# State-space mixer block followed by a ternary-weight gated feed-forward block

A Trainium2 kernel in raw Bass, and a series of changes to it. Each change is traced through the code, then its result is given.

`stage_a` walks `NB` blocks of 512 tokens in slots. It projects the input with weights split into high and low fp16 halves, applies the convolution and its gating, runs a chunked state-space scan per head, and then does the output projection, the residual and a normalisation into `x1_dram`. In the same slots it reduces the feed-forward weights to ternary values in `tern_dram`. `stage_b` reads both back and computes the gated feed-forward block with a second residual and normalisation. The input and output projections of `stage_a` share three rotating PSUM banks, `ring`, guarded by `big_full` and `big_free`, and many SBUF buffers have two halves. Explicit semaphore counts per step, head and chunk order the five engine queues and the transfers.

## The inputs

The reference program's inputs, by name, type and shape:

~~~text
L0_attn_u: float32 [2, 2048, 512]
L0_attn_W_in: float32 [2184, 512]
L0_attn_conv_w: float32 [1152, 4]
L0_attn_conv_b: float32 [1152]
L0_attn_dt_bias: float32 [8]
L0_attn_A_log: float32 [8]
L0_attn_D: float32 [8]
L0_attn_norm_w: float32 [1024]
L0_attn_W_out: float32 [512, 1024]
L0_ffn_W_up: float32 [2048, 512]
L0_ffn_W_gate: float32 [2048, 512]
L0_ffn_W_down: float32 [512, 2048]
~~~

## The kernel

This version passes the check below. Parts that the changes do not touch are left out, as marked.

~~~python
from contextlib import ExitStack
import concourse.bass as bass
from concourse import mybir
F32 = mybir.dt.float32
F16 = mybir.dt.float16
ALU = mybir.AluOpType
ACT = mybir.ActivationFunctionType
AX = mybir.AxisListType
P = 128
D = 512
NB = 8
T = 512
C = T // P
H = 8
N = 64
KD = D // P
QC = H + 1
KF = 16
COL_CB = 2 * H * P
COL_DT = COL_CB + 2 * N
WCOL = COL_DT + H
FW = KF * D
QW = FW // NB // 2
SU = 16.0
SW = 64.0
SY = 64.0
SX = 64.0
INV = 1.0 / (SU * SW)
XS = SY / (2.0 * SU * SW)
EPS = 1e-5
EPS_Q = 1e-8
ULP = 2.0 ** -23
BIG = 3
TILES = 2 * H + 1
SLOTS = 10
CB_AT = 7
DT_V = 9
PIECES = [(COL_CB, 2 * N + H)] + [(c0, 512) for c0 in range(0, COL_CB, 512)]
N_IN, N_ABS = len(PIECES), 12
def wait(eng, sem, value):
    if isinstance(value, int) and value <= 0:
        return
    eng.wait_ge(sem, value)
def wait_apart(eng, sem, value, passed):
    wait(eng, sem, value)
    if not isinstance(value, int):
        eng.sem_inc(passed, 1)
def is_at(t, value):
    return isinstance(t, int) and t == value
def tile_bank(n, j):
    if is_at(n, 0):
        return j % BIG, j // BIG
    return (j - C) % BIG, n * 7 + (j - C) // BIG
def tile_count(n, j):
    return j + 1 if is_at(n, 0) else n * 21 + (j - C + 1)
def abs_engine(i):
    return (1, i // 4 + 1) if i % 4 == 3 else (0, i - i // 4 + 1)
def abs_done(h):
    return h if h < 4 else min(2 * h - 3, N_ABS - 2)
def tile_of_conv(i):
    return 2 * i if i <= CB_AT else 2 * CB_AT + 1
def tile_of_z(h):
    return 2 * h + 1 if h < CB_AT else TILES - 1
def tile_column(j):
    return j * P if j < 2 * CB_AT else COL_CB if j == 2 * CB_AT else (j - 1) * P
def conv_weights(i):
    return i if i < CB_AT else H if i == CB_AT else CB_AT
def silu_count(n, i):
    return n * 10 + (i + 1 if i < CB_AT else i + 2)
def chunk_bank(n, c):
    g = 2 * TILES + c - (TILES if is_at(n, NB - 1) else 0)
    return g % BIG, n * 7 + g // BIG
def chunk_count(n, c):
    return n * 21 + (2 * TILES + c + 1 - (TILES if is_at(n, NB - 1) else 0))
def build(nc, a, out):
    with ExitStack() as ctx:
        keep = {
            "cum_dram": nc.dram_tensor("cum_dram", [2, C, H, P], F32, kind="Internal").ap(),
            "tern_dram": nc.dram_tensor("tern_dram", [3, NB, P, 2 * QW], F16, kind="Internal").ap(),
            "x1_dram": nc.dram_tensor("x1_dram", [NB, C, P, D], F32, kind="Internal").ap(),
            "weights": ctx.enter_context(nc.sbuf_tensor("weights", [P, 2 * KD * WCOL], F16)),
            "ident": ctx.enter_context(nc.sbuf_tensor("ident", [P, P], F32)),
            "ffn_scale": ctx.enter_context(nc.sbuf_tensor("ffn_scale", [P, 3], F32)),
            "exponent": ctx.enter_context(nc.sbuf_tensor("exponent", [P, C], F32)),
            "raw": ctx.enter_context(nc.sbuf_tensor("raw", [P, 2, 2048], F32)),
            "xin_in": ctx.enter_context(nc.semaphore("xin_in")),
            "tern_in": [ctx.enter_context(nc.semaphore(f"tern_in{w}")) for w in range(3)],
        }
        keep["passed"] = {e: ctx.enter_context(nc.semaphore(f"passed_{e}")) for e in ("sp", "pe", "pool", "dve")}
        stage_a(nc, a, keep)
        stage_b(nc, keep, out)
def stage_a(nc, a, keep):
# ... lines 93 to 95 left out
    with ExitStack() as ctx:
        def sb(name, shape, dt=F32):
            return ctx.enter_context(nc.sbuf_tensor(name, shape, dt))
        def sem(name):
            return ctx.enter_context(nc.semaphore(name))
        def bank(name):
            return ctx.enter_context(nc.psum_tensor(name, [P, 512], F32))
# ... lines 103 to 165 left out
        cum_t = sb("cum_t", [C * H, P])
        stats = sb("stats", [P, 2, 6])
        mv = sb("mv", [P, 2, 2])
        var_e = sb("var_e", [P, 2])
        rstd = sb("rstd", [P, 2])
        ms = sb("ms", [P, C])
        rms = sb("rms", [P, C])
        ring = [bank(f"ring{k}") for k in range(BIG)]
        p_turn, p_st, p_y, p_misc, p_ssq = (bank(x) for x in ("p_turn", "p_st", "p_y", "p_misc", "p_ssq"))
        consts_in = sem("consts_in")
        raw_in = [sem(f"raw_in{k}") for k in range(2)]
        abs_in = [sem(f"abs_in{k}") for k in range(4)]
        rawq_in = [sem(f"rawq_in{k}") for k in range(2)]
        u_in = sem("u_in")
        utok_in = [sem(f"utok_in{k}") for k in range(2)]
        cumt_out = sem("cumt_out")
        cumb_in = [sem(f"cumb_in{h}") for h in range(H)]
        x1_out = [sem(f"x1_out{k}") for k in range(2)]
        tern_out = [sem(f"tern_out{k}") for k in range(2)]
        made = sem("made")
        consts_ok = sem("consts_ok")
        a_exp = sem("a_exp")
        w_hi_ok = sem("w_hi_ok")
        w_lo_ok = sem("w_lo_ok")
        wout_in = sem("wout_in")
        wout_ok = sem("wout_ok")
        abs_ok = [sem(f"abs_ok{k}") for k in range(2)]
        abs_col_ok = sem("abs_col_ok")
# ... lines 194 to 199 left out
        big_full = sem("big_full")
        big_free = [sem(f"big_free{k}") for k in range(BIG)]
        halo_ok = sem("halo_ok")
        tap_ok = sem("tap_ok")
# ... lines 204 to 232 left out
        rms_ok = sem("rms_ok")
        stat_ok = sem("stat_ok")
        mv_ok = sem("mv_ok")
        var_ok = sem("var_ok")
        rstd_ok = sem("rstd_ok")
        x1_ok = sem("x1_ok")
        def raw_piece(m):
            w = PIECES[m][1]
            return raw[:, m % 2, 0:KD * w].rearrange("p (k e) -> p k e", k=KD)
        def gated_parts(n):
            return (last_hi, last_lo) if is_at(n, NB - 1) else (y_hi, y_lo)
        def late_chunk(t, s):
            return s // 2 if is_at(t, NB - 1) and s % 2 == 1 and 0 < s < 2 * C else None
        def raw_arrived(m):
            return raw_in[m % 2], 16 * (m // 2 + 1)
        def abs_buffer(i):
            return wide[:, i % 4, :] if i % 4 < 2 else raw[:, i % 4 - 2, :]
        def run_steps(eng, step):
            step(0, 0)
            with eng.Fori(0, (NB - 2) // 2) as i:
                step(i * 2 + 1, 1)
                step(i * 2 + 2, 0)
            step(NB - 1, 1)
            step(NB, 0)
        block = ctx.enter_context(nc.Block())
        @block.sync
        def _(sp):
            def load_raw(m):
                if m >= 2:
                    sp.wait_ge(w_hi_ok, m - 1)
                    sp.wait_ge(w_lo_ok, m - 1)
                c0, w = PIECES[m]
                sp.dma_start(raw_piece(m), a["w_in"][:, :, c0:c0 + w]).then_inc(raw_in[m % 2], 16)
            def load_abs(i):
                if i >= 4:
                    k, count = abs_engine(i - 4)
                    sp.wait_ge(abs_ok[k], count)
                elif i >= 2:
                    sp.wait_ge(w_lo_ok, N_IN)
                    sp.wait_ge(w_hi_ok, N_IN)
                sp.dma_start(abs_buffer(i).rearrange("p (n q) -> p n q", n=2),
                             a["w_ffn"][i // 4, 2 * (i % 4):2 * (i % 4) + 2].rearrange("n p q -> p n q")).then_inc(abs_in[i % 4], 16)
            def store_cum(n, par):
                wait_apart(sp, misc_free, n * 3 + 2, passed["sp"])
                sp.dma_start(cum_dram[par].rearrange("c h p -> (c h) p"), cum_t[:, :]).then_inc(cumt_out, 16)
                sp.wait_ge(cumt_out, n * 16 + 16)
            def load_cum(n, par, h):
                wait_apart(sp, seg_ok, n * H + (h + 1 - H), passed["sp"])
                wait_apart(sp, grow_ok, n * H + (h + 1 - H), passed["sp"])
                src = cum_dram[par, :, h, :].rearrange("(o c) p -> o c p", o=1).broadcast_to([P, C, P])
                sp.dma_start(cum_b[:, h, :, :], src).then_inc(cumb_in[h], 16)
            def store_x1(n, c):
                wait_apart(sp, x1_ok, n * C + (c + 1), passed["sp"])
                sp.dma_start(x1_dram[n, c], res[:, c % 2, :]).then_inc(x1_out[c % 2], 16)
            def load_utok(n, c):
                wait_apart(sp, stat_ok, n * C + (c - 1), passed["sp"])
                sp.dma_start(u_tok[:, c % 2, :], a["u_tok"][n, c]).then_inc(utok_in[c % 2], 16)
            load_raw(0)
            sp.dma_start(u_raw, a["u_t"][0]).then_inc(u_in, 16)
            load_raw(1)
            for dst, src in ((conv_w[:, :, :], a["conv_w"]), (conv_b[:, :], a["conv_b"]), (norm_w[:, :], a["norm_w"])):
                sp.dma_start(dst, src).then_inc(consts_in, 16)
            for dst, src in ((dt_bias, a["dt_bias"]), (a_log, a["a_log"]), (d_skip, a["d_skip"])):
                sp.dma_start(dst[:, :], src.rearrange("(o h) -> o h", o=1).broadcast_to([P, H])).then_inc(consts_in, 16)
            load_raw(2)
            load_abs(0)
            load_raw(3)
            load_abs(1)
            load_raw(4)
            sp.dma_start(cum_b[:, :, :, :].rearrange("p h c t -> p (h c t)"), a["w_out"]).then_inc(wout_in, 16)
            for i in range(2, N_ABS):
                load_abs(i)
            store_cum(0, 0)
            sp.wait_ge(wout_ok, 3)
            for h in range(H):
                load_cum(0, 0, h)
            k, count = abs_engine(N_ABS - 3)
            sp.wait_ge(abs_ok[k], count)
            def step(t, par):
                for s in range(SLOTS):
                    if s == 0 and not (is_at(t, NB) or is_at(t, NB - 1)):
                        wait_apart(sp, silu_ok, t * 10 + 10, passed["sp"])
                        sp.dma_start(u_raw, a["u_t"][t + 1]).then_inc(u_in, 16)
                    late = late_chunk(t, s - 1)
                    if late is not None:
                        if late < 2:
                            load_utok(t - 1, late + 2)
                        store_x1(t - 1, late)
                    if s == 0 and not (is_at(t, 0) or is_at(t, NB - 1)):
                        load_utok(t - 1, 2)
                        load_utok(t - 1, 3)
                        store_x1(t - 1, 0)
                        store_x1(t - 1, 1)
                    if s == 1 and not (is_at(t, 0) or is_at(t, NB - 1)):
                        store_x1(t - 1, 2)
                        store_x1(t - 1, 3)
                    if is_at(t, NB):
                        continue
                    if s == (8 if is_at(t, NB - 1) else 2):
                        load_utok(t, 0)
                        load_utok(t, 1)
                    if s <= 5:
                        wait_apart(sp, tern_ok, t * 6 + (s - 1), passed["sp"])
                        sp.dma_start(raw_q[:, s % 2, :],
                                     a["w_ffn"][s // 2, t, :, (s % 2) * QW:(s % 2 + 1) * QW]).then_inc(rawq_in[s % 2], 16)
                    if 3 <= s <= 8:
                        k = s - 3
                        wait_apart(sp, tern_ok, t * 6 + (k + 1), passed["sp"])
                        sp.dma_start(tern_dram[k // 2, t, :, (k % 2) * QW:(k % 2 + 1) * QW],
                                     tern[:, k % 2, :]).then_inc(tern_out[k % 2], 16)
                    if is_at(t, NB - 1):
                        if s == 9:
                            sp.wait_ge(big_full, chunk_count(NB - 2, C - 1))
                            sp.dma_start(raw[:, 0, :].rearrange("p (c d) -> p c d", c=C),
                                         x1_dram[0].rearrange("c p d -> p c d")).then_inc(keep["xin_in"], 16)
                            sp.wait_ge(big_full, tile_count(NB - 1, TILES - 1))
                            for k in range(2):
# ... lines 350 to 353 left out
                        continue
                    if s == 7:
                        store_cum(t + 1, 1 - par)
                        for h in range(7):
                            load_cum(t + 1, 1 - par, h)
                    if s == 8:
                        load_cum(t + 1, 1 - par, 7)
            run_steps(sp, step)
            for k in range(2):
                sp.wait_ge(x1_out[k], 16 * NB * C // 2)
                sp.wait_ge(tern_out[k], 16 * NB * 3)
        @block.tensor
        def _(pe):
            def dt_proj(n):
                pe.wait_ge(u_lo_ok, n + 1)
                if is_at(n, 0):
                    pe.wait_ge(w_lo_ok, 1)
                wait(pe, misc_free, n * 3)
                for c in range(C):
# ... lines 373 to 383 left out
                pe.matmul(p_misc[:, C * H:2 * C * H], ones[:, :], flat, start=True, stop=True).then_inc(misc_full, 1)
            def cum_turn(n, par):
                pe.wait_ge(misc_free, n * 3 + 1)
                pe.transpose(p_misc[0:C * H, 0:P], cum[:, par, :, :].rearrange("p c h -> p (c h)"),
                             ident[:, :]).then_inc(misc_full, 1)
            def tile(n, j):
                b, used = tile_bank(n, j)
                wait(pe, big_free[b], used)
                col = tile_column(j)
                if is_at(n, 0) and col % 512 == 0 and col < COL_CB:
                    pe.wait_ge(w_lo_ok, col // 512 + 2)
                i = 0
                for k in range(KD):
                    for us, ws in ((u_hi, 0), (u_lo, 0), (u_hi, 1)):
                        mm = pe.matmul(ring[b][:, :], w_in[:, ws, k, col:col + P], us[:, k * T:(k + 1) * T],
                                       start=(i == 0), stop=(i == 3 * KD - 1))
                        i += 1
                mm.then_inc(big_full, 1)
            def chunk_out(n, c, heads=range(H)):
                b, used = chunk_bank(n, c)
                if 0 in heads:
                    pe.wait_ge(big_free[b], used)
                if c == 0:
                    if is_at(n, 0):
                        pe.wait_ge(wout_ok, 3)
                hi, lo = gated_parts(n)
                for h in heads:
                    if c == 0 and (h == 0 or h >= H - 2):
                        pe.wait_ge(ylo_ok, n * H + max(h + 1, H - 2))
                    for ys, ws in ((hi, 0), (hi, 1), (lo, 0)):
                        mm = pe.matmul(ring[b][:, :], ys[:, h, c * P:(c + 1) * P], w_out[:, ws, h, :],
                                       start=(h == 0 and ys is hi and ws == 0),
                                       stop=(h == H - 1 and ys is lo))
                if H - 1 in heads:
                    mm.then_inc(big_full, 1)
            def cb(t):
                pe.wait_ge(silu_ok, silu_count(t, CB_AT))
                pe.wait_ge(misc_free, t * 3 + 2)
                for c in range(C):
                    mm = pe.matmul(p_misc[:, c * P:(c + 1) * P], b_ch[:, c * P:(c + 1) * P],
                                   c_ch[:, c * P:(c + 1) * P], start=True, stop=True)
                mm.then_inc(misc_full, 1)
            def turn_b(t):
                wait_apart(pe, turn_free, t * 9, passed["pe"])
                for c in range(C):
                    mm = pe.transpose(p_turn[:, c * N:(c + 1) * N], b_ch[:, c * P:(c + 1) * P], ident[0:N, 0:N])
                mm.then_inc(turn_full, 1)
            def turn_x(t, h):
                pe.wait_ge(turn_free, t * 9 + (h + 1))
                if h == 1:
                    pe.wait_ge(silu_ok, silu_count(t, QC - 1))
                for c in range(C):
                    mm = pe.transpose(p_turn[:, c * P:(c + 1) * P], x_ch[:, h, c * P:(c + 1) * P], ident[:, :])
                mm.then_inc(turn_full, 1)
# ... lines 438 to 455 left out
            def sum_squares(n):
                pe.wait_ge(sqsum_ok, n * (H - 1) + (H - 1))
                wait(pe, ms_ok, n)
                for c in range(C):
                    mm = pe.matmul(p_ssq[:, c:c + 1], sq_sum[:, c * P:(c + 1) * P], ones[:, 0:1], start=True, stop=True)
                mm.then_inc(ssq_full, 1)
# ... lines 462 to 469 left out
            def step(t, par):
                for s in range(SLOTS):
                    if is_at(t, NB - 1):
                        if s < 2 * C:
                            chunk_out(t - 1, s // 2, range(0, H // 2) if s % 2 == 0 else range(H // 2, H))
                    elif s <= 1 and not is_at(t, 0):
                        chunk_out(t - 1, 2 * s)
                    if s == (1 if is_at(t, NB - 1) else 0) and not is_at(t, 0):
                        sum_squares(t - 1)
                    if s == 0 and not is_at(t, NB):
                        cb(t)
                        turn_b(t)
                        turn_x(t, 0)
                    if s <= 1 and not (is_at(t, 0) or is_at(t, NB - 1)):
                        chunk_out(t - 1, 2 * s + 1)
                    if is_at(t, NB):
                        continue
                    more = not is_at(t, NB - 1)
                    if s == 2 and more:
                        dt_proj(t + 1)
                    if s >= 2 and more:
                        tile(t + 1, tile_of_conv(s - 2 if s < 9 else QC - 1))
                        tile(t + 1, tile_of_z(s - 2))
                    if s == 8 and more:
                        tile(t + 1, tile_of_conv(CB_AT))
                    if s == 5 and more:
                        cum_proj(t + 1)
# ... lines 497 to 509 left out
        def _(act):
            def w_hi(m):
                act.wait_ge(*raw_arrived(m))
                c0, w = PIECES[m]
                act.activation(w_in[:, 0, :, c0:c0 + w], raw_piece(m), ACT.Copy, scale=SW).then_inc(w_hi_ok, 1)
            def abs_piece(i):
                if abs_engine(i)[0] != 0:
# ... lines 517 to 525 left out
            def conv_in(n, par, i):
# ... lines 527 to 532 left out
                wait(act, tap_ok, v * 3 - 3)
                wait(act, silu_ok, silu_count(n, i - 2))
                act.activation(pre[:, buf, 3:3 + T], ring[b][:, :], ACT.Copy, scale=INV)
                act.activation(acc[:, buf, :], ring[b][:, :], ACT.Identity, bias=tap_bias[:, q:q + 1],
                               scale=tap3[:, q:q + 1]).then_inc(big_free[b], 1)
            def conv_tanh(n, par, i):
                v = n * QC + i
                buf = (par + i) % 2
                act.wait_ge(tap_ok, v * 3 + 3)
                act.activation(th[:, buf, :], acc[:, buf, :], ACT.Tanh,
                               scale=1.0 if i == CB_AT else 1.0 / XS).then_inc(th_ok, 1)
            def z_tanh(n, h):
                b, _ = tile_bank(n, tile_of_z(h))
                act.wait_ge(big_full, tile_count(n, tile_of_z(h)))
                if h >= 2:
                    b2, used2 = tile_bank(n, tile_of_z(h - 2))
                    act.wait_ge(big_free[b2], used2 + 1)
                act.activation(thz[:, h % 2, :], ring[b][:, :], ACT.Tanh, scale=0.5 * INV).then_inc(thz_ok, 1)
            def dt_exp(n):
                act.wait_ge(dt_v, n * DT_V + 2)
                act.activation(dt_e[:, :, :], dt_n[:, :, :], ACT.Exp).then_inc(dt_a, 1)
            def dt_ln(n):
                act.wait_ge(dt_v, n * DT_V + 3)
                act.activation(dt_l[:, :, :], dt_w[:, :, :], ACT.Ln).then_inc(dt_a, 1)
            def decay(n, par):
                act.wait_ge(misc_free, n * 3 + 1)
                act.activation(dec[:, par, :, :], darg[:, :, :], ACT.Exp).then_inc(dec_ok, 1)
# ... lines 560 to 594 left out
            for h in range(H):
# ... lines 596 to 610 left out
                if h == 4:
                    act.wait_ge(wout_ok, 1)
                    act.activation(w_out[:, 0, :, :].rearrange("p h d -> p (h d)"),
                                   cum_b[:, :, :, :].rearrange("p h c t -> p (h c t)"), ACT.Copy).then_inc(wout_ok, 1)
                while done < abs_done(h):
                    abs_piece(done)
# ... lines 617 to 646 left out
        def _(pool):
# ... lines 648 to 661 left out
            for h in range(H):
                ins = pool.tensor_scalar(cum_b[:, h, :, :], cum_b[:, h, :, :], norm_s[:, h:h + 1], None, ALU.mult)
            ins.then_inc(wout_ok, 1)
            rows = cum_b[:, :, :, :].rearrange("p h c t -> p (h c t)")
            w_out_hi, w_out_lo = (w_out[:, k, :, :].rearrange("p h d -> p (h d)") for k in range(2))
            pool.wait_ge(wout_ok, 2)
            pool.tensor_tensor(w_out_lo, rows, w_out_hi, ALU.subtract).then_inc(wout_ok, 1)
            def rms_root(n):
                pool.wait_ge(ms_ok, n + 1)
                pool.tensor_tensor(rms[:, :], ms[:, :], exponent[:, :], ALU.pow).then_inc(rms_ok, 1)
            def norm_root(n, c):
                pool.wait_ge(var_ok, n * C + (c + 1))
                pool.tensor_tensor(rstd[:, c % 2:c % 2 + 1], var_e[:, c % 2:c % 2 + 1], exponent[:, 0:1],
                                   ALU.pow).then_inc(rstd_ok, 1)
# ... lines 676 to 682 left out
            def state0(t, par, h):
                wait_apart(pool, y_full, t * H + (h - 1), passed["pool"])
                pool.tensor_copy(st[0:N, h % 2, 0, :], carry[:, par, h, :]).then_inc(st0_ok, 1)
            def c_decay(t, h):
                pool.wait_ge(grow_ok, t * H + (h + 1))
                pool.tensor_tensor(c_dec[0:N, h % 2, :, :], grow[:, h % 2, :, :],
                                   c_ch[:, :].rearrange("n (c p) -> n c p", c=C), ALU.mult).then_inc(cdec_ok, 1)
# ... lines 690 to 694 left out
            def y_low(t, h):
                wait_apart(pool, yhi_ok, t * H + (h + 1), passed["pool"])
                hi, lo = gated_parts(t)
                pool.tensor_tensor(lo[:, h, :], yg[:, :], hi[:, h, :], ALU.subtract).then_inc(ylo_ok, 1)
            def add_squares(t, h):
                pool.wait_ge(sq_ok, t * H + (h + 1))
                wait(pool, sqsum_ok, t * (H - 1) + (h - 1))
                pool.tensor_tensor(sq_sum[:, :], sq_sum[:, :], sq[:, :], ALU.add).then_inc(sqsum_ok, 1)
            def step(t, par):
                for s in range(SLOTS):
# ... lines 705 to 726 left out
        def _(dve):
            def w_lo(m):
                dve.wait_ge(w_hi_ok, m + 1)
                c0, w = PIECES[m]
                dve.scalar_tensor_tensor(w_in[:, 1, :, c0:c0 + w], raw_piece(m), SW, w_in[:, 0, :, c0:c0 + w],
                                         ALU.mult, ALU.subtract).then_inc(w_lo_ok, 1)
            def abs_piece(i):
                if abs_engine(i)[0] != 1:
# ... lines 735 to 738 left out
            def split_u(n):
                dve.wait_ge(u_hi_ok, n + 1)
                dve.scalar_tensor_tensor(u_lo[:, :], u_raw, SU, u_hi[:, :], ALU.mult,
                                         ALU.subtract).then_inc(u_lo_ok, 1)
            def conv(n, par, i):
# ... lines 744 to 746 left out
                buf = (par + i) % 2
                dve.wait_ge(big_free[b], used + 1)
                dve.tensor_copy(pre[:, buf, 0:3], halo[:, par, q, :]).then_inc(halo_ok, 1)
                dve.wait_ge(halo_ok, v + 1)
                dve.tensor_copy(halo[:, par, q, :], pre[:, buf, T:T + 3])
                for k in range(3):
# ... lines 753 to 755 left out
                    dve.scalar_tensor_tensor(acc[:, buf, :], pre[:, buf, tap:tap + T], taps[:, q, tap:tap + 1],
                                             acc[:, buf, :], ALU.mult, ALU.add).then_inc(tap_ok, 1)
            def silu(n, par, i):
                q = conv_weights(i)
# ... lines 760 to 762 left out
                if q < H:
                    dve.scalar_tensor_tensor(x_ch[:, q, :], th[:, buf, :], 1.0, acc[:, buf, :], ALU.add,
                                             ALU.mult).then_inc(silu_ok, 1)
                    return
                wait(dve, cdec_ok, n * H)
                dve.scalar_tensor_tensor(c_ch[:, :], th[0:N, buf, :], 1.0, acc[0:N, buf, :], ALU.add,
                                         ALU.mult).then_inc(silu_ok, 1)
                dve.scalar_tensor_tensor(b_ch[:, :], th[N:P, buf, :], 1.0, acc[N:P, buf, :], ALU.add,
                                         ALU.mult).then_inc(silu_ok, 1)
            def z_gate(n, h):
                b, used = tile_bank(n, tile_of_z(h))
                dve.wait_ge(thz_ok, n * H + (h + 1))
                wait(dve, yg_ok, n * H + (h + 1 - H))
                dve.scalar_tensor_tensor(z_ch[:, h, :], thz[:, h % 2, :], 1.0, ring[b][:, :], ALU.add,
                                         ALU.mult).then_inc(big_free[b], 1)
            def dt_first(n):
                base = n * DT_V
                dve.wait_ge(misc_full, n * 4 + 1)
                dve.scalar_tensor_tensor(dt_x[:, :, :], p_misc[:, 0:C * H].rearrange("p (c h) -> p c h", c=C), INV,
                                         dt_bias[:, :].unsqueeze(1).broadcast_to([P, C, H]), ALU.mult,
                                         ALU.add).then_inc(dt_v, 1)
                dve.wait_ge(dt_v, base + 1)
                dve.scalar_tensor_tensor(dt_n[:, :, :], dt_x[:, :, :], -1.0, dt_x[:, :, :], ALU.mult,
                                         ALU.min).then_inc(dt_v, 1)
            def dt_second(n):
                base = n * DT_V
                dve.wait_ge(dt_a, n * 2 + 1)
                dve.tensor_scalar(dt_w[:, :, :], dt_e[:, :, :], 1.0, 1.0 + ULP, ALU.add, ALU.max).then_inc(dt_v, 1)
                dve.wait_ge(dt_v, base + 3)
                dve.tensor_scalar(dt_m[:, :, :], dt_w[:, :, :], -1.0, None, ALU.add).then_inc(dt_v, 1)
                dve.wait_ge(dt_v, base + 4)
                dve.reciprocal(dt_r[:, :, :], dt_m[:, :, :]).then_inc(dt_v, 1)
            def dt_third(n, par):
# ... lines 796 to 802 left out
                dve.scalar_tensor_tensor(dts[:, par, :, :], dt_x[:, :, :], 0.0, dt_s[:, :, :], ALU.max,
                                         ALU.add).then_inc(dt_v, 1)
                dve.wait_ge(dt_v, base + 8)
                dve.tensor_tensor(da[:, :, :], dts[:, par, :, :], a_neg[:, :].unsqueeze(1).broadcast_to([P, C, H]),
# ... lines 807 to 814 left out
            def cum_turned(n):
                dve.wait_ge(misc_full, n * 4 + 3)
                wait(dve, cumt_out, n * 16)
                dve.tensor_copy(cum_t[:, :], p_misc[0:C * H, 0:P]).then_inc(misc_free, 1)
            def cb_read(t):
                dve.wait_ge(misc_full, t * 4 + 4)
                dve.tensor_tensor(cb_mask[:, :, :], p_misc[:, :].rearrange("p (c s) -> p c s", c=C),
                                  tri[:, :].unsqueeze(1).broadcast_to([P, C, P]), ALU.mult).then_inc(misc_free, 1)
# ... lines 823 to 836 left out
            def state_update(t, par, h, c):
                if c == 0:
                    dve.wait_ge(st_full, t * H + (h + 1))
                    dve.wait_ge(grow_ok, t * H + (h + 1))
                    dve.wait_ge(st0_ok, t * H + (h + 1))
                else:
                    dve.wait_ge(st_ok, t * 32 + (h * 4 + c))
                dst = st[0:N, h % 2, c + 1, :] if c < C - 1 else carry[:, par, h, :]
                dve.scalar_tensor_tensor(dst, st[0:N, h % 2, c, :], grow[:, h % 2, c, P - 1:P],
                                         p_st[0:N, c * P:(c + 1) * P], ALU.mult, ALU.add).then_inc(st_ok, 1)
            def skip(t, h):
                dve.wait_ge(y_full, t * H + (h + 1))
                wait(dve, yg_ok, t * H + h)
                dve.scalar_tensor_tensor(y_ch[:, :], x_ch[:, h, :], d_skip[:, h:h + 1], p_y[:, :],
                                         ALU.mult, ALU.add).then_inc(y_ok, 1)
            def mean_square(n):
                k = (SY * SW) ** 2
                dve.wait_ge(ssq_full, n + 1)
                dve.tensor_scalar(ms[:, :], p_ssq[:, 0:C], k / (H * P), k * EPS, ALU.mult, ALU.add).then_inc(ms_ok, 1)
            def residual(n, c):
                b, used = chunk_bank(n, c)
                dve.wait_ge(big_full, chunk_count(n, c))
                if c == 0:
                    dve.wait_ge(rms_ok, n + 1)
                dve.wait_ge(utok_in[c % 2], n * 32 + 16 * (c // 2 + 1))
                wait(dve, x1_out[c % 2], n * 32 + 16 * (c // 2))
                dve.scalar_tensor_tensor(res[:, c % 2, :], ring[b][:, :], rms[:, c:c + 1], u_tok[:, c % 2, :],
                                         ALU.mult, ALU.add).then_inc(big_free[b], 1)
                dve.wait_ge(big_free[b], used + 1)
                dve.bn_stats(stats[:, c % 2, :], res[:, c % 2, :]).then_inc(stat_ok, 1)
                wait_apart(dve, stat_ok, n * C + (c + 1), passed["dve"])
                dve.bn_aggr(mv[:, c % 2, :], stats[:, c % 2, :]).then_inc(mv_ok, 1)
                dve.wait_ge(mv_ok, n * C + (c + 1))
                dve.tensor_scalar(var_e[:, c % 2:c % 2 + 1], mv[:, c % 2, 1:2], EPS, None, ALU.add).then_inc(var_ok, 1)
            def normalise(n, c):
                dve.wait_ge(rstd_ok, n * C + (c + 1))
                dve.tensor_scalar(res[:, c % 2, :], res[:, c % 2, :], mv[:, c % 2, 0:1], rstd[:, c % 2:c % 2 + 1],
                                  ALU.subtract, ALU.mult).then_inc(x1_ok, 1)
            def quantise(t, k):
                w, half = k // 2, k % 2
                dve.wait_ge(rawq_in[half], t * 48 + 16 * (k // 2 + 1))
                dve.tensor_scalar(tneg[:, half, :], raw_q[:, half, :], nthr[:, w:w + 1], -1.0, ALU.is_ge,
                                  ALU.add).then_inc(tneg_ok, 1)
                dve.wait_ge(tneg_ok, t * 6 + (k + 1))
                wait(dve, tern_out[half], t * 48 + 16 * (k // 2))
                dve.scalar_tensor_tensor(tern[:, half, :], raw_q[:, half, :], thr[:, w:w + 1], tneg[:, half, :],
                                         ALU.is_gt, ALU.add).then_inc(tern_ok, 1)
            dve.memset(ones[:, :], 1.0)
            dve.memset(halo[:, :, :, :], 0.0)
# ... lines 886 to 921 left out
            def ffn_scales():
                for k, count in (abs_engine(N_ABS - 2), abs_engine(N_ABS - 1)):
                    dve.wait_ge(abs_ok[k], count)
                dve.tensor_reduce(abs_col[:, :], abs_sum[:, :, :], AX.X, ALU.add).then_inc(abs_col_ok, 1)
                dve.wait_ge(abs_full, 1)
                dve.tensor_scalar(ffn_scale[:, :], p_ssq[:, 0:3], 1.0 / (FW * P), EPS_Q, ALU.mult, ALU.add).then_inc(scale_ok, 1)
                dve.wait_ge(scale_ok, 1)
                dve.tensor_scalar(thr[:, :], ffn_scale[:, :], 0.5, None, ALU.mult).then_inc(scale_ok, 1)
# ... lines 930 to 1007 left out
def stage_b(nc, keep, out):
# ... lines 1009 to 1011 left out
    with ExitStack() as ctx:
        def sb(name, shape, dt=F32):
            return ctx.enter_context(nc.sbuf_tensor(name, shape, dt))
        def sem(name):
            return ctx.enter_context(nc.semaphore(name))
        def bank(name):
            return ctx.enter_context(nc.psum_tensor(name, [P, 512], F32))
# ... lines 1019 to 1060 left out
        def run_steps(eng, step):
            step(0, 0)
            step(1, 1)
            with eng.Fori(0, (NB - 4) // 2) as i:
                step(i * 2 + 2, 0)
                step(i * 2 + 3, 1)
            step(NB - 2, 0)
            step(NB - 1, 1)
        def has_up(t):
            return not is_at(t, NB - 1)
        def has_turn(t):
            return not (is_at(t, NB - 1) or is_at(t, NB - 2))
        block = ctx.enter_context(nc.Block())
        @block.sync
        def _(sp):
            def load_x(n):
                wait_apart(sp, px_full, n * KD, passed["sp"])
                sp.dma_start(x_in[:, :, :], x1_dram[n].rearrange("c p d -> p c d")).then_inc(xin_in, 16)
            def load_res(n, c):
                wait_apart(sp, res_ok, n * C + (c - 1), passed["sp"])
                sp.dma_start(x_res[:, c % 2, :], x1_dram[n, c]).then_inc(xres_in[c % 2], 16)
            def store(n, c):
                wait_apart(sp, y_ok, n * C + (c + 1), passed["sp"])
                sp.dma_start(out[n, c], y[:, c % 2, :]).then_inc(y_out[c % 2], 16)
            load_x(1)
            sp.dma_start(t_down[:, :, :].rearrange("p k d -> p (k d)").rearrange("p (n q) -> p n q", n=NB),
                         tern_dram[2].rearrange("n p q -> p n q")).then_inc(tern_in[2], 16)
            def step(t, par):
                if has_turn(t):
                    load_x(t + 2)
                load_res(t, 0)
                load_res(t, 1)
                store(t, 0)
                load_res(t, 2)
                store(t, 1)
                load_res(t, 3)
                store(t, 2)
                store(t, 3)
            run_steps(sp, step)
            for k in range(2):
                sp.wait_ge(y_out[k], 16 * NB * C // 2)
        @block.tensor
        def _(pe):
            def turn(n, k):
                if k == 0:
                    pe.wait_ge(xin_in, n * 16 + 16)
                wait(pe, xlo_ok, n * KD + (k - 1))
                for c in range(C):
                    mm = pe.transpose(p_x[k % 2][:, c * P:(c + 1) * P], x_in[:, c, k * P:(k + 1) * P], ident[:, :])
                mm.then_inc(px_full, 1)
            def up_gate(n, par, m):
                if m == 0:
                    pe.wait_ge(xlo_ok, n * KD + KD)
                for w, banks, read, full in ((0, p_up, act_ok, up_full), (1, p_gate, hid_ok, gate_full)):
                    if is_at(n, 0) and m == 0:
                        pe.wait_ge(tern_in[w], 16)
                    wait(pe, read, n * KF + (m - 1))
                    i = 0
                    for k in range(KD):
                        for xs in (x_hi, x_lo):
                            mm = pe.matmul(banks[m % 2][:, :], t_ug_k[:, w, k, m * P:(m + 1) * P], xs[:, par, k, :],
                                           start=(i == 0), stop=(i == 2 * KD - 1))
                            i += 1
                    mm.then_inc(full, 1)
            def down(n, par, c):
                if c == 0:
                    pe.wait_ge(hlo_ok, n * KF + KF)
                    if is_at(n, 0):
                        pe.wait_ge(tern_in[2], 16)
                wait(pe, res_ok, n * C + (c - 1))
                i = 0
                for m in range(KF):
                    for hs in (h_hi, h_lo):
                        mm = pe.matmul(p_down[c % 2][:, :], hs[:, par, m, c * P:(c + 1) * P], t_down[:, m, :],
                                       start=(i == 0), stop=(i == 2 * KF - 1))
                        i += 1
                mm.then_inc(down_full, 1)
            for k in range(KD):
                turn(0, k)
            for m in range(KF):
                up_gate(0, 0, m)
                if m >= KF - KD:
                    turn(1, m - (KF - KD))
            def step(t, par):
                for m in range(KF):
                    if has_up(t):
                        up_gate(t + 1, 1 - par, m)
                    if m % 4 == 3:
                        if has_turn(t):
                            turn(t + 2, m // 4)
                        down(t, par, m // 4)
            run_steps(pe, step)
        @block.scalar
        def _(act):
            def x_high(n, par, k):
                act.wait_ge(px_full, n * KD + (k + 1))
                if k == 0:
                    wait(act, gate_full, n * KF - KF)
                act.activation(x_hi[:, par, k, :], p_x[k % 2][:, :], ACT.Copy, scale=SX).then_inc(xhi_ok, 1)
            def hidden(n, par, m):
                act.wait_ge(up_full, n * KF + (m + 1))
                wait(act, act_ok, n * KF + (m - 1))
                act.activation(th[:, m % 2, :], p_up[m % 2][:, :], ACT.Tanh, scale=tanh_scale[:, 0:1]).then_inc(th_ok, 1)
                act.wait_ge(hid_ok, n * KF + (m + 1))
                if m == 0:
                    wait(act, down_full, n * C - C)
                act.activation(h_hi[:, par, m, :], hid[:, m % 2, :], ACT.Copy).then_inc(hhi_ok, 1)
            for k in range(KD):
                x_high(0, 0, k)
            act.wait_ge(scales_ok, 3)
            for m in range(KF):
                hidden(0, 0, m)
                if m >= KF - KD:
                    x_high(1, 1, m - (KF - KD))
            def step(t, par):
                for m in range(KF):
                    if has_up(t):
                        hidden(t + 1, 1 - par, m)
                    if m % 4 == 3 and has_turn(t):
                        x_high(t + 2, par, m // 4)
            run_steps(act, step)
        @block.gpsimd
        def _(pool):
            def step(t, par):
                for c in range(C):
                    pool.wait_ge(var_ok, t * C + (c + 1))
                    pool.tensor_tensor(rstd[:, c % 2:c % 2 + 1], var_e[:, c % 2:c % 2 + 1], exponent[:, 0:1],
                                       ALU.pow).then_inc(rstd_ok, 1)
            run_steps(pool, step)
        @block.vector
        def _(dve):
# ... lines 1192 to 1204 left out
            def hidden_low(n, par, m):
                dve.wait_ge(hhi_ok, n * KF + (m + 1))
                dve.tensor_tensor(h_lo[:, par, m, :], hid[:, m % 2, :], h_hi[:, par, m, :], ALU.subtract).then_inc(hlo_ok, 1)
            def residual(n, c):
                dve.wait_ge(down_full, n * C + (c + 1))
                dve.wait_ge(xres_in[c % 2], n * 32 + 16 * (c // 2 + 1))
                dve.scalar_tensor_tensor(res[:, c % 2, :], p_down[c % 2][:, :], out_scale[:, 0:1], x_res[:, c % 2, :],
                                         ALU.mult, ALU.add).then_inc(res_ok, 1)
                dve.wait_ge(res_ok, n * C + (c + 1))
                dve.bn_stats(stats[:, c % 2, :], res[:, c % 2, :]).then_inc(stat_ok, 1)
                wait_apart(dve, stat_ok, n * C + (c + 1), passed["dve"])
                dve.bn_aggr(mv[:, c % 2, :], stats[:, c % 2, :]).then_inc(mv_ok, 1)
                dve.wait_ge(mv_ok, n * C + (c + 1))
                dve.tensor_scalar(var_e[:, c % 2:c % 2 + 1], mv[:, c % 2, 1:2], EPS, None, ALU.add).then_inc(var_ok, 1)
            def normalise(n, c):
                dve.wait_ge(rstd_ok, n * C + (c + 1))
                wait(dve, y_out[c % 2], n * 32 + 16 * (c // 2))
                dve.tensor_scalar(y[:, c % 2, :], res[:, c % 2, :], mv[:, c % 2, 0:1], rstd[:, c % 2:c % 2 + 1],
                                  ALU.subtract, ALU.mult).then_inc(y_ok, 1)
# ... lines 1224 to 1252 left out
def kernel(L0_attn_u, L0_attn_W_in, L0_attn_conv_w, L0_attn_conv_b, L0_attn_dt_bias, L0_attn_A_log, L0_attn_D,
# ... lines 1254 to 1265 left out
    def conv_rows(v):
        v = np.asarray(v).reshape(inner + 2 * N, -1)
        v = np.concatenate([v[:inner], v[inner + N:], v[inner:inner + N]], axis=0)
        return v.reshape(QC, P, -1).transpose(1, 0, 2)
    def tiles(v):
        return v.reshape(-1, P, v.shape[1]).transpose(1, 0, 2).reshape(P, -1)
# ... lines 1272 to 1287 left out
    a = {k[3:]: nc.dram_tensor(k, v.shape, mybir.dt.from_np(v.dtype), kind="ExternalInput").ap() for k, v in arrays.items()}
    out = nc.dram_tensor("out", (NB, C, P, D), F32, kind="ExternalOutput").ap()
# ... lines 1290 to 1294 left out
~~~

## The check

Each version is built for the chip and then run in the instruction-level simulator with its race detector on. The run must end, and the outputs must be finite and agree with the reference within bounds. A version can fail by a data race (a PSUM bank conflict among them), a semaphore race, a deadlock, NaN or inf, wrong values, a read of memory that it has not written, or a refusal by the build. The simulator fills memory that was never written with NaN and refuses most reads of bytes that still belong to an earlier tile.

## Change 1, to the kernel above

~~~diff
--- before.py
+++ after.py
@@ -417,13 +417,13 @@
                 if H - 1 in heads:
                     mm.then_inc(big_full, 1)
             def cb(t):
-                pe.wait_ge(silu_ok, silu_count(t, CB_AT))
                 pe.wait_ge(misc_free, t * 3 + 2)
                 for c in range(C):
                     mm = pe.matmul(p_misc[:, c * P:(c + 1) * P], b_ch[:, c * P:(c + 1) * P],
                                    c_ch[:, c * P:(c + 1) * P], start=True, stop=True)
                 mm.then_inc(misc_full, 1)
             def turn_b(t):
+                wait_apart(pe, silu_ok, silu_count(t, CB_AT), passed["pe"])
                 wait_apart(pe, turn_free, t * 9, passed["pe"])
                 for c in range(C):
                     mm = pe.transpose(p_turn[:, c * N:(c + 1) * N], b_ch[:, c * P:(c + 1) * P], ident[0:N, 0:N])
@@ -477,8 +477,8 @@
                     if s == (1 if is_at(t, NB - 1) else 0) and not is_at(t, 0):
                         sum_squares(t - 1)
                     if s == 0 and not is_at(t, NB):
+                        turn_b(t)
                         cb(t)
-                        turn_b(t)
                         turn_x(t, 0)
                     if s <= 1 and not (is_at(t, 0) or is_at(t, NB - 1)):
                         chunk_out(t - 1, 2 * s + 1)
~~~

The change moves the PE queue's `silu_ok` wait from `cb` into `turn_b`, as a `wait_apart`, and issues `turn_b` before `cb`. Two things are to be checked: whether `b_ch` and `c_ch` are complete before `cb` reads them without a `silu_ok` wait of its own, and whether the `turn_free` and `misc_free` counts awaited in the new order can be reached without the later PE work.

`silu` raises `silu_ok` ten times per step: once per `x_ch` tile, and at `CB_AT` once for `c_ch` and then once for `b_ch`. `silu_count(t, CB_AT)` is `t * 10 + 9`, which covers seven `x_ch` tiles, `c_ch` and `b_ch`. `turn_b(t)` awaits that count and now stands ahead of `cb(t)` on the PE queue, so the queue reaches the matmuls of `cb` only after the wait has passed. Both operands are complete.

`turn_x(t, h)` awaits `turn_free` at `t * 9 + (h + 1)`, so a step has nine turns, and the `t * 9` in `turn_b` counts reads of earlier steps' turns. `cb(t)` writes `p_misc`, which `cb_read(t)` turns into step `t`'s `cb_mask`. Those earlier reads take nothing from it.

The `misc_free` count `t * 3 + 2` is reached by `cum_turned(t)`, and `store_cum` awaits it in slot 7 of the previous step, or ahead of step 0. The old order awaited it ahead of `turn_b(t)`, so it needs no turn of step `t`. Neither wait depends on the work queued behind it.

Verdict: it passes the check.

Result: the version passed the check.

## Change 2, to the kernel above

This one passes the check and is taken as given; later changes start from it.

~~~diff
--- before.py
+++ after.py
@@ -328,7 +328,10 @@
                         store_x1(t - 1, 3)
                     if is_at(t, NB):
                         continue
-                    if s == (8 if is_at(t, NB - 1) else 2):
+                    if is_at(t, NB - 1) and s == 8:
+                        for c in range(C):
+                            load_utok(t, c)
+                    if s == 2 and not is_at(t, NB - 1):
                         load_utok(t, 0)
                         load_utok(t, 1)
                     if s <= 5:
~~~

## Change 3, on top of change 2

~~~diff
--- before.py
+++ after.py
@@ -178,6 +178,7 @@
         rawq_in = [sem(f"rawq_in{k}") for k in range(2)]
         u_in = sem("u_in")
         utok_in = [sem(f"utok_in{k}") for k in range(2)]
+        utok_late_in = [sem(f"utok_late_in{k}") for k in range(2)]
         cumt_out = sem("cumt_out")
         cumb_in = [sem(f"cumb_in{h}") for h in range(H)]
         x1_out = [sem(f"x1_out{k}") for k in range(2)]
@@ -241,6 +242,14 @@
             return raw[:, m % 2, 0:KD * w].rearrange("p (k e) -> p k e", k=KD)
         def gated_parts(n):
             return (last_hi, last_lo) if is_at(n, NB - 1) else (y_hi, y_lo)
+        def residual_buffers(n, c):
+            if is_at(n, NB - 1) and c >= 2:
+                return th[:, c % 2, :], thz[:, c % 2, :]
+            return u_tok[:, c % 2, :], res[:, c % 2, :]
+        def utok_arrived(n, c):
+            if is_at(n, NB - 1) and c >= 2:
+                return utok_late_in[c % 2], 16
+            return utok_in[c % 2], n * 32 + 16 * (c // 2 + 1)
         def late_chunk(t, s):
             return s // 2 if is_at(t, NB - 1) and s % 2 == 1 and 0 < s < 2 * C else None
         def raw_arrived(m):
@@ -283,10 +292,13 @@
                 sp.dma_start(cum_b[:, h, :, :], src).then_inc(cumb_in[h], 16)
             def store_x1(n, c):
                 wait_apart(sp, x1_ok, n * C + (c + 1), passed["sp"])
-                sp.dma_start(x1_dram[n, c], res[:, c % 2, :]).then_inc(x1_out[c % 2], 16)
+                sp.dma_start(x1_dram[n, c], residual_buffers(n, c)[1]).then_inc(x1_out[c % 2], 16)
             def load_utok(n, c):
-                wait_apart(sp, stat_ok, n * C + (c - 1), passed["sp"])
-                sp.dma_start(u_tok[:, c % 2, :], a["u_tok"][n, c]).then_inc(utok_in[c % 2], 16)
+                if is_at(n, NB - 1) and c >= 2:
+                    sp.wait_ge(silu_ok, NB * 10)
+                else:
+                    wait_apart(sp, stat_ok, n * C + (c - 1), passed["sp"])
+                sp.dma_start(residual_buffers(n, c)[0], a["u_tok"][n, c]).then_inc(utok_arrived(n, c)[0], 16)
             load_raw(0)
             sp.dma_start(u_raw, a["u_t"][0]).then_inc(u_in, 16)
             load_raw(1)
@@ -319,8 +331,9 @@
                             load_utok(t - 1, late + 2)
                         store_x1(t - 1, late)
                     if s == 0 and not (is_at(t, 0) or is_at(t, NB - 1)):
-                        load_utok(t - 1, 2)
-                        load_utok(t - 1, 3)
+                        if not is_at(t, NB):
+                            load_utok(t - 1, 2)
+                            load_utok(t - 1, 3)
                         store_x1(t - 1, 0)
                         store_x1(t - 1, 1)
                     if s == 1 and not (is_at(t, 0) or is_at(t, NB - 1)):
@@ -861,19 +874,22 @@
                 dve.wait_ge(big_full, chunk_count(n, c))
                 if c == 0:
                     dve.wait_ge(rms_ok, n + 1)
-                dve.wait_ge(utok_in[c % 2], n * 32 + 16 * (c // 2 + 1))
-                wait(dve, x1_out[c % 2], n * 32 + 16 * (c // 2))
-                dve.scalar_tensor_tensor(res[:, c % 2, :], ring[b][:, :], rms[:, c:c + 1], u_tok[:, c % 2, :],
-                                         ALU.mult, ALU.add).then_inc(big_free[b], 1)
+                dve.wait_ge(*utok_arrived(n, c))
+                u_c, res_c = residual_buffers(n, c)
+                if not (is_at(n, NB - 1) and c >= 2):
+                    wait(dve, x1_out[c % 2], n * 32 + 16 * (c // 2))
+                dve.scalar_tensor_tensor(res_c, ring[b][:, :], rms[:, c:c + 1], u_c, ALU.mult,
+                                         ALU.add).then_inc(big_free[b], 1)
                 dve.wait_ge(big_free[b], used + 1)
-                dve.bn_stats(stats[:, c % 2, :], res[:, c % 2, :]).then_inc(stat_ok, 1)
+                dve.bn_stats(stats[:, c % 2, :], res_c).then_inc(stat_ok, 1)
                 wait_apart(dve, stat_ok, n * C + (c + 1), passed["dve"])
                 dve.bn_aggr(mv[:, c % 2, :], stats[:, c % 2, :]).then_inc(mv_ok, 1)
                 dve.wait_ge(mv_ok, n * C + (c + 1))
                 dve.tensor_scalar(var_e[:, c % 2:c % 2 + 1], mv[:, c % 2, 1:2], EPS, None, ALU.add).then_inc(var_ok, 1)
             def normalise(n, c):
                 dve.wait_ge(rstd_ok, n * C + (c + 1))
-                dve.tensor_scalar(res[:, c % 2, :], res[:, c % 2, :], mv[:, c % 2, 0:1], rstd[:, c % 2:c % 2 + 1],
+                res_c = residual_buffers(n, c)[1]
+                dve.tensor_scalar(res_c, res_c, mv[:, c % 2, 0:1], rstd[:, c % 2:c % 2 + 1],
                                   ALU.subtract, ALU.mult).then_inc(x1_ok, 1)
             def quantise(t, k):
                 w, half = k // 2, k % 2
~~~

The change places the last two chunks' residual inputs and results in `th` and `thz`, with `utok_late_in` for their loads, and skips `load_utok` at step `NB`. Two things are to be checked: whether `silu_ok` at `NB * 10` means that all uses of `th` have ended, and whether `thz` is free when `residual` writes it without an `x1_out` wait.

`conv_tanh` writes `th` and `silu` reads it. A step raises `silu_ok` eight times for `x_ch` tiles, once for `c_ch` and once for `b_ch`, so `NB * 10` = 80 equals `silu_count(7, 8)`, the last read of `th`. The PE queue awaits the same 80 in `turn_x(7, 1)`, ahead of `chunk_out(7, 0)`, so the sync queue can get it. Each `utok_late_in` takes one load, so 16 means that load has landed. The other loads bring each `utok_in` to 240, the highest count still awaited.

`z_tanh` writes `thz`, and `z_gate` reads it and raises `big_free`. Numbering ring uses from 0, step 7's tiles are 143 to 159, and `chunk_out` of its chunks 0, 1 and 2 are 164, 165 and 166. Their `big_free` waits, 54 in bank 2, 55 in bank 0 and 55 in bank 1, cover every use through 163, hence every `z_gate`. `residual(7, 2)` awaits `big_full` at 167, raised by use 166. Chunks 2 and 3 each fill their own half once, and `normalise` and `store_x1` take the same half, so no earlier store reads it.

Verdict: it passes the check.

Result: the version passed the check.

## Change 4, on top of change 2

~~~diff
--- before.py
+++ after.py
@@ -303,7 +303,7 @@
             for i in range(2, N_ABS):
                 load_abs(i)
             store_cum(0, 0)
-            sp.wait_ge(wout_ok, 3)
+            sp.wait_ge(wout_ok, 4)
             for h in range(H):
                 load_cum(0, 0, h)
             k, count = abs_engine(N_ABS - 3)
@@ -319,8 +319,9 @@
                             load_utok(t - 1, late + 2)
                         store_x1(t - 1, late)
                     if s == 0 and not (is_at(t, 0) or is_at(t, NB - 1)):
-                        load_utok(t - 1, 2)
-                        load_utok(t - 1, 3)
+                        if not is_at(t, NB):
+                            load_utok(t - 1, 2)
+                            load_utok(t - 1, 3)
                         store_x1(t - 1, 0)
                         store_x1(t - 1, 1)
                     if s == 1 and not (is_at(t, 0) or is_at(t, NB - 1)):
~~~

The change raises the `wout_ok` count that the sync queue awaits before the first `load_cum` calls from 3 to 4, and skips the `load_utok` calls at step `NB`. Two things are to be checked: whether the increments of `wout_ok` add up to the awaited count, and whether the remaining loads bring `utok_in` to each count that `residual` awaits.

`wout_ok` is raised in a chain. The Pool queue's scaling of `cum_b` ends with the first increment. The scalar queue awaits 1, copies the high half into `w_out` and adds the second. The Pool queue awaits 2, subtracts into `w_out_lo` and adds the third. `w_out` is then complete, and the chain stops at 3.

The sync queue now asks for 4 ahead of `load_cum(0, 0, h)`, so it stays there. Each `cumb_in[h]` remains at 0 of 16. `load_cum` awaits `seg_ok` and `grow_ok` before refilling `cum_b`, so these count its readers; with no data for step 0 the first `grow_ok` cannot be made. `c_decay(0, 0)` on the Pool queue awaits `grow_ok` at 1 and stops. `quantise(0, 0)` lacks `rawq_in[0]` at 16, since that load is also behind the sync queue's wait. All chained increments are spent, so 4 is never met.

The second place holds: eight steps with two loads per half make 16 × 16 = 256, the count `residual(7, 2)` awaits. The deadlock comes long before it.

Verdict: it deadlocks.

Result: the version deadlocked.

~~~text
DeadlockException: Deadlock detected!
simulate(): machine quiescent with 27 timeline(s) still parked — deadlock:
  core 0 I-3406: parked on SemWait { wait: SyncWait { sync_type: semaphore, id: 121, ant_name: Some("cumb_in0"), wait_mode: sem_ge_imm, wait_value: Some(16), wait_reg: None }, receive_overhead_ns: 8 }
  core 0 I-3407: parked on DeviceAcquire { device: Engine { engine: Activation, component: WAIT_STAGE }, role: OTHER, parts: DeviceParts { mask: 65535, mode: 0 } }
  core 0 I-3408: parked on DeviceAcquire { device: Engine { engine: Activation, component: WAIT_STAGE }, role: OTHER, parts: DeviceParts { mask: 65535, mode: 0 } }
  core 0 I-3409: parked on DeviceAcquire { device: Engine { engine: Activation, component: WAIT_STAGE }, role: OTHER, parts: DeviceParts { mask: 65535, mode: 0 } }
[cut]
~~~
